# A change to a kernel

A Trainium2 kernel in raw Bass. Each change is traced through the code before it is run; then its result is given, and at the end why.

## The inputs

From the reference program:

~~~python
kernel_name = 'mk_adaln_d1_jaxref_r4_9c84b6'
~~~

The reference program's inputs, by name, type and shape:

~~~text
L0_attn_X: float32 [4, 512, 512]
L0_attn_W_in: float32 [1536, 512]
L0_attn_b_in: float32 [1536]
L0_attn_W_out: float32 [512, 512]
L0_attn_b_out: float32 [512]
L0_ffn_gate_w: float32 [64, 512]
L0_ffn_gu_w: float32 [64, 256, 512]
L0_ffn_dp_w: float32 [64, 512, 128]
L0_ffn_sh_gate_w: float32 [128, 512]
L0_ffn_sh_up_w: float32 [128, 512]
L0_ffn_sh_down_w: float32 [512, 128]
L0_ffn_sh_gate1_w: float32 [1, 512]
L0_c: float32 [4, 512]
L0_wmod: float32 [512, 3072]
~~~

## The kernel

This version passes the check below. Parts that the changes do not touch are left out, as marked.

~~~python
from contextlib import ExitStack
import numpy as np
import concourse.bass as bass
from concourse import mybir
ALU = mybir.AluOpType
ACT = mybir.ActivationFunctionType
F32 = mybir.dt.float32
BF16 = mybir.dt.bfloat16
I32 = mybir.dt.int32
U32 = mybir.dt.uint32
P = 128
BATCH = 4
SEQ = 512
D = 512
KC = D // P
TPB = SEQ // P
TOKENS = BATCH * SEQ
TILES = TOKENS // P
ROT = D // 2
HALF = ROT // 2
EXPERTS = 64
TOPK = 8
INNER = 128
EV = EXPERTS + 1
GU = 2 * INNER
WROW = KC * GU + D
WSLOTS = 4
SLOT_COLS = TOKENS // P
PAIRS = TOKENS * TOPK
XW = D + EXPERTS
EXPERT_TILES = TOKENS * TOPK // P + EXPERTS
PLAN = EXPERT_TILES + 8
ROUND = 8
AHEAD = 7
YBUFS = 4
# ... lines 36 to 47 stand in the diff
ROOT_GUESS = 1.8348545e-20
C_ID, C_TRI, C_TRI65, C_FLAT = 0, 128, 256, 256 + EV
CONSTS = C_FLAT + PLAN
# ... lines 51 to 56 stand in the diff
    def mark(self, ins):
        ins.then_inc(self.sem, 1)
        self.n += 1
        return self.start + self.n
def build(nc, x_in, w_in, b_col, b_row, w_out, b_out, gates, experts, c_t, w_mod, tables, rope_rows,
          rope_cols, out):
    slots = nc.dram_tensor("slot_table", [P * EXPERTS * SLOT_COLS, 1], I32)
    h2_rows = nc.dram_tensor("h2_rows", [TOKENS, XW], F32)
    y_rows = nc.dram_tensor("y_rows", [PAIRS, D], F32)
    h2t_kept = nc.dram_tensor("h2t_kept", [P, KC * SEQ], F32)
    mod_rows = nc.dram_tensor("mod_rows", [BATCH, NMOD * D], F32)
    ctx = ExitStack()
    with ctx:
        def sb(name, shape, dt=F32):
            return ctx.enter_context(nc.sbuf_tensor(name, shape, dt))
        def sem(name):
            return ctx.enter_context(nc.semaphore(name))
        x = sb("x", [P, TILES * D])
        front = sb("front", [P, KC * NMOD * D])
        region = [front[:, i * KC * D:(i + 1) * KC * D] for i in range(NMOD)]
# ... lines 77 to 87 left out
        wqkv = sb("wqkv", [P, KC * 3 * D])
        win = wqkv[:, :].rearrange("p (k e) -> p k e", k=KC)
# ... lines 90 to 105 left out
        ident = const[:, C_ID:C_ID + P]
# ... lines 107 to 111 left out
        pair = sb("pair", [P, TILES, TOPK], I32)
        first_row = sb("first_row", [P, EXPERTS], I32)
# ... lines 114 to 119 left out
        mean_var = sb("mean_var", [P, TILES, 2])
        rstd = sb("rstd", [P, TILES])
        shift = sb("shift", [P, TILES])
        std = sb("std", [P, TILES])
# ... lines 124 to 135 left out
        replaced = sb("replaced", [P, TPB, EXPERTS])
        mask = sb("mask", [P, TPB, EV], BF16)
        seen = sb("seen", [P, TPB + 1, EV], BF16)
        etop = sb("etop", [P, TPB, EXPERTS])
        wtok = sb("wtok", [P, TPB, EXPERTS])
# ... lines 141 to 144 left out
        gate_sh = sb("gate_sh", [P, TILES])
        rank_i = sb("rank_i", [P, TPB, EXPERTS], I32)
        rank_c = sb("rank_c", [P, TPB, EXPERTS], I32)
        key = sb("key", [P, TPB, EXPERTS])
        ktop = sb("ktop", [P, TILES, TOPK])
        spot = sb("spot", [P, TPB, TOPK], I32)
        spot_p = sb("spot_p", [P, TPB, TOPK], I32)
        spot_c = sb("spot_c", [P, TPB, TOPK], I32)
        place = [sb(f"place{i}", [P, TPB, TOPK], I32) for i in range(2)]
        arow = region[5][:, 0:D]
        count_f = sb("count_f", [EV, 1])
        count_i = sb("count_i", [EV, 1], I32)
        tiles_i = sb("tiles_i", [EV, 1], I32)
        tiles_f = sb("tiles_f", [EV, 1])
        col_step = sb("col_step", [EV, 1])
        cum = sb("cum", [EV, 1])
        past = sb("past", [EV, PLAN])
        plan_f = sb("plan_f", [1, 2, PLAN])
        plan = sb("plan", [1, 2, PLAN], I32)
        cum_i = sb("cum_i", [1, EV], I32)
        rounds_f = sb("rounds_f", [1, 1])
        rounds_i = sb("rounds_i", [1, 1], I32)
        xg = [front[:, i * XW:(i + 1) * XW] for i in range(ROUND)]
        gid = sb("gid", [P, ROUND], I32)
        sid = sb("sid", [P, ROUND], I32)
        wgt = sb("wgt", [P, ROUND])
# ... lines 171 to 181 stand in the diff
                 + [qcos[:, :], qsin[:, :], shared_act[:, :], shared_inter[:, :]]
                 + [shared_w[:, i * D:(i + 1) * D] for i in range(3)] + [region[5][:, i * D:(i + 1) * D] for i in (2, 3)])
        early = [early[k * TILES:(k + 1) * TILES] for k in range(EARLY)]
        assert all(len(e) == TILES for e in early)
        modr = [h2[0:BATCH, 0:3, :], h2T[0:BATCH, 0:3, :]]
        bout_r = h2[0:BATCH, 3, :]
# ... lines 188 to 194 stand in the diff
        s_cT = sem("s_cT")
        s_small = sem("s_small")
        s_wmod_part = [sem(f"s_wmod0_{k}") for k in range(KC)]
        s_wmod = [sem(f"s_wmod{i}") for i in range(NMOD)]
        s_x0 = sem("s_x0")
        s_x1 = sem("s_x1")
        s_xrest = sem("s_xrest")
        s_win = [sem("s_win_q"), sem("s_win_k"), sem("s_win_v")]
        s_att = sem("s_att")
        s_late = sem("s_late")
        s_modw = sem("s_modw")
        s_rows_a = sem("s_rows_a")
        s_rows_b = sem("s_rows_b")
        s_rows_g = sem("s_rows_g")
        s_prefill = sem("s_prefill")
        s_h2w = sem("s_h2w")
        s_kept = sem("s_kept")
        s_again = sem("s_again")
        s_scat = [sem("s_scat0"), sem("s_scat1")]
# ... lines 214 to 277 left out
        s_place = sem("s_place")
        s_cnt = sem("s_cnt")
        s_ntile = sem("s_ntile")
        s_cum = sem("s_cum")
        s_past = sem("s_past")
        s_flat = sem("s_flat")
        s_plan = sem("s_plan")
        s_w = sem("s_w")
        s_xg = [sem(f"s_xg{i}") for i in range(ROUND)]
        s_gid = sem("s_gid")
        s_sid = sem("s_sid")
        s_wgt = sem("s_wgt")
        s_T = sem("s_T")
        s_xT = sem("s_xT")
        s_G = sem("s_G")
        s_sl = sem("s_sl")
        s_in = sem("s_in")
        s_I = sem("s_I")
        s_iT = sem("s_iT")
# ... lines 297 to 305 stand in the diff
        s_pre = sem("s_pre")
        s_pool_sum = sem("s_pool_sum")
        s_row3 = sem("s_row3")
        s_out = sem("s_out")
        x_view = x_in.rearrange("(b i p) d -> b p i d", i=TPB, p=P)
        out_view = out.rearrange("(g p) d -> p g d", p=P)
        x_tiles = x[:, :].rearrange("p (g d) -> p g d", g=TILES)
        h2_view = h2_rows[:, 0:D].rearrange("(b i p) d -> b p i d", i=TPB, p=P)
        w_view = h2_rows[:, D:XW].rearrange("(b i p) e -> b p i e", i=TPB, p=P)
        y_view = y_rows[:, :].rearrange("(g p k) d -> g p k d", p=P, k=TOPK)
        def x_at(g):
            return x[:, bass.ds(g * D, D)]
        def mod_row(m, b):
            return mod_rows[b, m * D:(m + 1) * D].unsqueeze(0).to_broadcast([P, D])
        def apart(eng):
            eng.nop(nofuse=True)
        FIRST_TURN = (3, 5, 6, 7)
        LAST = BATCH - 1
        KEPT, HELD = 1, 2
# ... lines 325 to 329 left out
        HT = TPB // 2
        def finish_h2(eng, b, tiles=range(TPB)):
            eng.wait_ge(s_rows_b, 32 * (b + 1))
            eng.wait_ge(s_tpC, KC * (b + 1))
            for i in tiles:
                eng.tensor_tensor(h2[:, i, :], h2[:, i, :], rows_b[:, 0, :], ALU.mult).then_inc(s_h2m, 1)
                eng.wait_ge(s_h2m, TPB * b + i + 1)
                eng.tensor_tensor(h2[:, i, :], h2[:, i, :], rows_b[:, 1, :], ALU.add).then_inc(s_h2, 1)
        def rounds_used(eng):
            return eng.value_load(rounds_i[0:1, 0:1], min_val=0, max_val=ROUNDS - 1) + 1
        block = ctx.enter_context(nc.Block())
        @block.sync
        def _(sp):
# ... lines 343 to 345 left out
            sp.dma_start(x_tiles[:, 0:TPB, :], x_view[0]).then_inc(s_x0, 16)
# ... lines 347 to 369 left out
            def store_rows(half):
                sp.wait_ge(s_modr, half + 1)
                sp.dma_start(mod_rows[:, :].rearrange("b (m d) -> b m d", m=NMOD)[:, 3 * half:3 * half + 3, :],
                             modr[half]).then_inc(s_modw, 16)
                sp.wait_ge(s_modw, 16 * (half + 1))
            store_rows(0)
            load_rows_a(0)
            sp.dma_start(x_tiles[:, TPB:2 * TPB, :], x_view[1]).then_inc(s_x1, 16)
            for m in range(3, NMOD):
                load_wmod(m)
            for b in range(2, BATCH):
                sp.dma_start(x_tiles[:, b * TPB:(b + 1) * TPB, :], x_view[b]).then_inc(s_xrest, 16)
# ... lines 382 to 387 left out
            sp.dma_start(slots[:, :].rearrange("(p c) w -> p (c w)", p=P), tbl[:, 0:EXPERTS * SLOT_COLS]).then_inc(s_prefill, 16)
# ... lines 389 to 409 left out
            def load_w(e):
                slot = (e & (WSLOTS - 1)) * WROW
                sp.dma_start(wqkv[:, bass.ds(slot, WROW)], experts[bass.ds(e, 1)].rearrange("o p w -> (o p) w")).then_inc(s_w, 16)
# ... lines 413 to 431 left out
            picks_in(2)
            load_table(2)
            picks_in(3)
            for i in range(3, len(PARTS)):
                load_table(i)
            sp.wait_ge(s_plan, 2)
            def next_w(e):
                done = sp.value_load(cum_i[0:1, bass.ds(e - WSLOTS, 1)], min_val=1, max_val=EXPERT_TILES)
                sp.wait_ge(s_d, done)
                apart(sp)
                sp.wait_ge(s_w, 16 * e - 16)
                apart(sp)
                load_w(e)
            def all_landed(e):
                tiles = sp.value_load(cum_i[0:1, e:e + 1], min_val=e, max_val=EXPERT_TILES)
                for j, landed in enumerate(s_sc):
                    sp.wait_ge(landed, ((tiles + (YBUFS - 1 - j)) >> (YBUFS.bit_length() - 1)) * 16)
                    apart(sp)
            def read_early(k, groups):
# ... lines 451 to 458 stand in the diff
                next_w(e)
# ... lines 460 to 495 stand in the diff
            pool.iota(tbl[:, :], pattern=[[0, DUMMY_COL + 1]], base=PAIRS, channel_multiplier=0).then_inc(s_fill, 1)
            pool.iota(pair[:, :, :], pattern=[[P * TOPK, TILES], [1, TOPK]], base=0, channel_multiplier=TOPK).then_inc(s_fill, 1)
            pool.iota(first_row[:, :], pattern=[[TOKENS, EXPERTS]], base=0, channel_multiplier=0).then_inc(s_fill, 1)
            def put_pair(b, i, k, done):
                pool.indirect_dma_start(
                    out=slots[:, :], out_offset=bass.IndirectOffsetOnAxis(ap=place[b % 2][:, i, k:k + 1], axis=0),
                    in_=pair[:, b * TPB + i, k:k + 1], in_offset=None).then_inc(done, 16)
            def scatter(b, first, last):
                pool.wait_ge(s_place, b + 1)
                for n in range(first, last):
                    put_pair(b, n // TOPK, n % TOPK, s_scat[b % 2])
            def scatter_picks(i, tiles):
                for k in PICKS[i]:
                    for n in tiles:
                        put_pair(LAST, n, k, s_scat_last[i])
            def landed(b, n):
                pool.wait_ge(s_scat[b % 2], 16 * (TOPK * TPB * (b // 2) + n))
            pool.wait_ge(s_rows_a, 48)
            for i in range(TPB):
# ... lines 515 to 518 left out
                pool.tensor_tensor(x_at(i), x_at(i), rows_a[:, 2, :], ALU.add).then_inc(s_first_res, 1)
                pool.wait_ge(s_first_res, 2 * i + 2)
                pool.tensor_tensor(x_at(i), x_at(i), res_t, ALU.add).then_inc(s_res, 1)
# ... lines 522 to 532 left out
            def gather(t, s):
                if not (isinstance(t, int) and t < ROUND):
                    pool.wait_ge(s_T, t - ROUND + 1)
                    pool.wait_ge(s_wgt, t - ROUND + 1)
                apart(pool)
                pool.indirect_dma_start(
                    out=xg[s], out_offset=None, in_=h2_rows[:, :],
                    in_offset=bass.IndirectOffsetOnAxis(ap=gid[:, s:s + 1], axis=0),
                    bounds_check=TOKENS - 1, oob_is_err=False).then_inc(s_xg[s], 16)
            def put_rows(t, s):
                pool.wait_ge(s_sid, t + 1)
                pool.wait_ge(s_y, t + 1)
                apart(pool)
# ... lines 546 to 558 left out
            first_gathers(range(0, 3))
            pool.wait_ge(s_scat_last[0], 16 * TPB * len(PICKS[0]))
            scatter_picks(2, range(TPB))
            first_gathers(range(3, 5))
            pool.wait_ge(s_scat_last[1], 16 * TPB * len(PICKS[1]))
            scatter_picks(3, range(TPB))
            first_gathers(range(5, AHEAD))
            def round_pool(r):
                for s in range(ROUND):
                    for n in ([AHEAD, AHEAD + 1] if s == 0 else [s + AHEAD + 1] if s + 1 < ROUND else []):
                        pool.wait_ge(s_gid, r * ROUND + n + 1)
                        gather(r * ROUND + n, n % ROUND)
                    put_rows(r * ROUND + s, s)
            round_pool(0)
            used = rounds_used(pool)
            with pool.Fori(1, ROUNDS) as r:
                with pool.If(r < used):
                    round_pool(r)
            for n in range(AHEAD):
# ... lines 578 to 584 stand in the diff
            sc.wait_ge(s_cT, 16)
            sc.activation(silu_c[:, :], cT[:, :], ACT.Silu).then_inc(s_silu, 1)
            def norm1(b):
                sc.wait_ge(s_mv, b + 1)
                if b:
                    sc.wait_ge(s_tpA, KC * b)
                    sc.wait_ge(s_res, TPB * b)
                for i in range(TPB):
                    sc.activation(xn[:, i, :], x_at(b * TPB + i), ACT.Identity, bias=shift[:, b * TPB + i:b * TPB + i + 1],
                                  scale=rstd[:, b * TPB + i:b * TPB + i + 1]).then_inc(s_xn, 1)
            def turned_h(b, part=range(KC)):
                sc.wait_ge(s_modv, 1)
                if b:
                    sc.wait_ge(s_q, KC * b)
                for c in part:
                    sc.wait_ge(s_tpA, KC * b + c + 1)
                    at = c * BATCH + b
                    sc.activation(hT[:, c, :], bank[c % 2 if b else FIRST_TURN[c]][:, :], ACT.Identity, bias=firstc[:, at:at + 1],
                                  scale=firstc[:, KC * BATCH + at:KC * BATCH + at + 1]).then_inc(s_hT, 1)
# ... lines 604 to 613 left out
            def take_q(b, part=range(KC)):
# ... lines 615 to 618 left out
                for c in part:
# ... lines 620 to 629 left out
            def turned_h2(b, part=range(KC)):
# ... lines 631 to 636 left out
                for c in part:
# ... lines 638 to 706 left out
            def take_x(t, s):
                sc.wait_ge(s_T, t + 1)
# ... lines 709 to 716 left out
            def own_pairs(t, r, s):
                col = sc.value_load(plan[0:1, 0, bass.ds(t, 1)], min_val=0, max_val=DUMMY_COL)
# ... lines 719 to 721 left out
                e = ((col >> (SLOT_COLS.bit_length() - 1)) + (EXPERTS - 1)) & (EXPERTS - 1)
                sc.activation(wgt[:, s:s + 1], xg[s][:, bass.ds(e + D, 1)], ACT.Copy).then_inc(s_wgt, 1)
                sc.activation(sid[:, s:s + 1], tbl[:, bass.ds(col, 1)], ACT.Copy).then_inc(s_sid, 1)
            def round_act(r):
                for s in range(ROUND):
                    take_x(r * ROUND + s + 2, s + 2)
                    if not isinstance(r, int):
                        pass
                    elif s + 1 < ROUND:
                        sc.wait_ge(s_tbl[PART_OF_TILE[s]], 16)
                    else:
                        for i in range(3, len(PARTS)):
                            sc.wait_ge(s_tbl[i], 16)
                    own_pairs(r * ROUND + s, r, s)
                    silu(r * ROUND + s, s)
            take_x(0, 0)
            take_x(1, 1)
            sc.wait_ge(s_plan, 2)
            round_act(0)
            used = rounds_used(sc)
# ... lines 742 to 747 stand in the diff
                ve.wait_ge(t.sem, t.mark(ins))
            t0 = Tally(s_v)
            ve.memset(ones_bf[:, :], 1.0).then_inc(s_cst, 1)
            ve.memset(ones1[:, :], 1.0).then_inc(s_cst, 1)
            step(t0, ve.memset(heads[:, :], 0.0))
            for i in range(TPB):
                ve.memset(heads[i * QUAD:i * QUAD + 1, :], 1.0).then_inc(s_cst, 1)
            ve.memset(mask[:, :, 0:1], 1.0).then_inc(s_cst, 1)
            ve.memset(seen[:, TPB, :], 0.0).then_inc(s_cst, 1)
            def one_over_root(t, n, to, last, cols=slice(0, TPB)):
                step(t, ve.tensor_scalar(to.bitcast(I32), var[:, n, cols].bitcast(I32), 1, 0x7fffffff,
                                         ALU.logical_shift_right, ALU.bitwise_xor))
                step(t, ve.tensor_scalar(to, to, ROOT_GUESS, None, ALU.mult))
                for i in range(3):
                    step(t, ve.scalar_tensor_tensor(out=corr[:, n, cols], in0=to, scalar=-0.5, in1=to, op0=ALU.mult, op1=ALU.mult))
                    step(t, ve.tensor_tensor(corr[:, n, cols], corr[:, n, cols], var[:, n, cols], ALU.mult))
                    done = ve.scalar_tensor_tensor(out=to, in0=corr[:, n, cols], scalar=1.5, in1=to, op0=ALU.add, op1=ALU.mult)
                    if last is None or i < 2:
                        step(t, done)
                    else:
                        done.then_inc(last, 1)
# ... lines 769 to 773 left out
            def stats1(b, t=None, tiles=range(TPB)):
# ... lines 775 to 778 left out
                for i in range(TPB):
                    ve.wait_ge(s_vl, a - TPB + 1 + i)
                    apart(ve)
                    c = t.mark(ve.bn_aggr(mean_var[:, b * TPB + i, :], stats[:, i, :]))
                ve.wait_ge(s_vl, c)
                step(t, ve.tensor_scalar(var[:, 0, :], mean_var[:, at, 1], LN_EPS, None, ALU.add))
# ... lines 785 to 788 left out
            def residual(b, tiles=range(TPB)):
                for i in tiles:
# ... lines 791 to 795 left out
                    ve.scalar_tensor_tensor(out=res_t, in0=rows_a[:, 1, :], scalar=std[:, g:g + 1], in1=xn[:, i, :],
                                            op0=ALU.add, op1=ALU.mult).then_inc(s_pres, 1)
                    ve.wait_ge(s_pres, g - TPB + 1)
                    ve.scalar_tensor_tensor(out=x_at(g), in0=res_t, scalar=mean_var[:, g, 0:1], in1=rows_a[:, 2, :],
                                            op0=ALU.add, op1=ALU.add).then_inc(s_res, 1)
# ... lines 801 to 805 left out
            t0.mark(ve.tensor_copy(first[0], mod_bank[0]))
            step(t0, ve.tensor_scalar(first[1], mod_bank[1], 1.0, None, ALU.add))
# ... lines 808 to 810 left out
            def away_from_zero(m, to):
# ... lines 812 to 819 left out
                step(t0, ve.tensor_scalar(mod_t[2], mod_t[0], -1.0, None, ALU.add))
# ... lines 821 to 823 left out
            step(t0, ve.tensor_tensor(mod_t[0], bout_r, first[0], ALU.add))
            t0.mark(ve.tensor_tensor(modr[0][:, 1, :], modr[0][:, 0, :], first[1], ALU.mult))
# ... lines 826 to 829 left out
            def keys_values(b, tiles=range(TPB), between=None):
                for i in tiles:
# ... lines 832 to 836 left out
                    t.mark(ve.tensor_tensor(kb, bank[2][:, :], bias_kv[:, 0, :], ALU.add))
# ... lines 838 to 843 left out
                    step(t, ve.tensor_tensor(kb[:, 0:ROT], kb[:, 0:ROT], rope_t[:, 0:ROT], ALU.add))
# ... lines 845 to 848 left out
                    step(t, ve.tensor_tensor(vb, bank[3][:, :], bias_kv[:, 1, :], ALU.add))
# ... lines 850 to 853 left out
            def key_roots(b):
# ... lines 855 to 861 left out
                assert t.n == VA - 6 * TPB, t.n
            def rope_queries(b):
# ... lines 864 to 874 left out
                ve.tensor_tensor(qT[:, 1, :], qT[:, 1, :], rope_q[1], ALU.add).then_inc(s_qro, 1)
                assert t.n == VQ - 1, t.n
# ... lines 877 to 894 left out
            def spots(b, at, t):
                step(t, ve.tensor_scalar(spot[:, at, :], ktop[:, b * TPB:(b + 1) * TPB, :][:, at, :], -1.0, None, ALU.add))
# ... lines 897 to 899 left out
            def places(b):
# ... lines 901 to 906 left out
                step(t, ve.tensor_tensor(rank_c[:, :, :], rank_i[:, :, :],
                                         first_row[:, :].unsqueeze(1).to_broadcast([P, TPB, EXPERTS]), ALU.bitwise_or))
                ve.scalar_tensor_tensor(out=key[:, :, :], in0=rank_c[:, :, :], scalar=1.0, in1=mask[:, :, 1:EV],
                                        op0=ALU.add, op1=ALU.mult).then_inc(s_key, 1)
# ... lines 911 to 917 left out
                assert t.n == VD, t.n
            def weights(b):
# ... lines 920 to 926 left out
                step(t, ve.tensor_scalar(sh1[:, :], esh[:, :], 1.0, None, ALU.add))
                ve.reciprocal(gate_sh[:, b * TPB:(b + 1) * TPB], sh1[:, :]).then_inc(s_gate, 1)
                step(t, ve.reciprocal(rsum[:, :], esum[:, :]))
                ve.tensor_tensor(wtok[:, :, :], wtok[:, :, :], rsum[:, :].unsqueeze(2).to_broadcast([P, TPB, EXPERTS]),
                                 ALU.mult).then_inc(s_wt, 1)
            VB = 3 * TPB + 12
            def add_x(b, i, t=None):
# ... lines 934 to 940 left out
                step(t, ve.tensor_tensor(g, bank[4 + i % 2][:, :], g, ALU.add))
                ve.nop().then_inc(s_or, 1)
                step(t, ve.bn_stats(stats2[:, i, :], g))
                apart(ve)
                step(t, ve.bn_aggr(mean_var2[:, i, :], stats2[:, i, :]))
            def roots2(b):
                t = Tally(s_vb, VB * b + 3 * TPB)
                step(t, ve.tensor_scalar(var[:, 1, :], mean_var2[:, :, 1], LN_EPS, None, ALU.add))
# ... lines 949 to 951 left out
                assert t.n == VB - 3 * TPB
            def roots2_half(b, j, t):
                at = slice(HT * j, HT * j + HT)
                step(t, ve.tensor_scalar(var[:, 1, at], mean_var2[:, at, 1], LN_EPS, None, ALU.add))
# ... lines 956 to 958 left out
            def choose_half(b, j, t):
# ... lines 960 to 975 left out
                for i in range(TPB)[at]:
                    step(t, ve.tensor_tensor(seen[:, i + 1, :], seen[:, i, :], mask[:, i, :], ALU.add))
# ... lines 978 to 980 left out
            def places_half(b, j, t):
# ... lines 982 to 989 left out
                step(t, ve.tensor_tensor(rank_c[:, at, :], rank_i[:, at, :],
                                         first_row[:, :].unsqueeze(1).to_broadcast([P, HT, EXPERTS]), ALU.bitwise_or))
                ve.scalar_tensor_tensor(out=key[:, at, :], in0=rank_c[:, at, :], scalar=1.0, in1=mask[:, at, 1:EV],
                                        op0=ALU.add, op1=ALU.mult).then_inc(s_key, 1)
# ... lines 994 to 999 left out
            def choose(b):
# ... lines 1001 to 1008 left out
                apart(ve)
# ... lines 1010 to 1017 left out
                for i in range(TPB):
                    step(t, ve.tensor_tensor(seen[:, i + 1, :], seen[:, i, :], mask[:, i, :], ALU.add))
                    ve.nop().then_inc(s_mask, 1)
                assert t.n == VC, t.n
# ... lines 1022 to 1030 left out
            def shared_sum(b, tiles=range(TPB)):
                for i in tiles:
                    g = b * TPB + i
                    ve.wait_ge(s_shd, g + 1)
                    ve.scalar_tensor_tensor(out=x_at(g), in0=bank[down_banks[b][i]][:, :], scalar=gate_sh[:, g:g + 1],
                                            in1=x_at(g), op0=ALU.mult, op1=ALU.add).then_inc(s_sht, 1)
            def tokens(t, n):
                col = ve.value_load(plan[0:1, 0, bass.ds(t, 1)], min_val=0, max_val=DUMMY_COL)
                if not (isinstance(t, int) and t < ROUND):
                    ve.wait_ge(s_T, t - ROUND + 1)
# ... lines 1041 to 1056 left out
            t0.mark(ve.tensor_scalar(modr[1][:, 0, :], mod_bank[4], 1.0, None, ALU.add))
# ... lines 1058 to 1067 left out
            for b in range(BATCH):
# ... lines 1069 to 1094 left out
                else:
# ... lines 1096 to 1112 left out
                    step(t0, ve.tensor_scalar(count_f[:, :], count_i[:, :], float(P - 1), None, ALU.add))
# ... lines 1114 to 1118 left out
                    step(t0, ve.tensor_scalar(col_step[:, :], tiles_f[:, :], -1.0, float(SLOT_COLS), ALU.mult, ALU.add))
# ... lines 1120 to 1122 left out
                    t0.mark(ve.tensor_copy(cum_i[:, :], bank[6][0:1, 8:8 + EV]))
                    step(t0, ve.tensor_scalar(rounds_f[:, :], bank[6][0:1, 8 + EV - 1:8 + EV], -1.0, None, ALU.add))
# ... lines 1125 to 1129 left out
                    t0.mark(ve.tensor_tensor(plan_f[:, 0, :], bank[7][0:1, 0:PLAN], const[0:1, C_FLAT:C_FLAT + PLAN], ALU.add))
# ... lines 1131 to 1142 left out
                    ve.wait_ge(s_sht, TILES)
            def gated(t, s):
                ve.wait_ge(s_wgt, t + 1)
# ... lines 1146 to 1151 left out
            def take_y(t, r, s):
                ve.wait_ge(s_d, t + 1)
                if not (isinstance(t, int) and t < YBUFS):
                    ve.wait_ge(s_sc[s % YBUFS], 16 * (ROUND // YBUFS) * r + 16 * (s // YBUFS))
                ve.tensor_copy(yb[s % YBUFS], bank[4 + s % 2][:, :]).then_inc(s_y, 1)
            def take_inter(t, s):
                ve.wait_ge(s_I, t + 1)
                if not (isinstance(t, int) and t < 2):
                    ve.wait_ge(s_d, t - 1)
                ve.tensor_copy(iT[s % 2], bank[6 + s % 2][:, 0:P]).then_inc(s_iT, 1)
            LISTS = [(), (5,), (6,), (7, 8), (9, 10), (11, 12), (13,), (14,)]
            def first_lists(s):
                for n in LISTS[s]:
                    if n < AHEAD:
                        first_tokens([n])
                    else:
                        if n == AHEAD:
                            for i in range(3, len(PARTS)):
                                ve.wait_ge(s_tbl[i], 16)
                        tokens(n, n % ROUND)
            def round_ve(r):
                for s in range(ROUND):
                    t = r * ROUND + s
                    if isinstance(r, int):
                        first_lists(s)
                    else:
                        tokens(t + AHEAD, (s + AHEAD) % ROUND)
                    if not (isinstance(t, int) and t < 1):
                        take_inter(t - 1, (s - 1) % 2)
                    gated(t, s)
                    if not (isinstance(t, int) and t < 2):
                        take_y(t - 2, r if s >= 2 else r - 1, (s - 2) % ROUND)
            round_ve(0)
            used = rounds_used(ve)
            with ve.Fori(1, ROUNDS) as r:
                with ve.If(r < used):
                    round_ve(r)
            take_inter(used * ROUND - 1, ROUND - 1)
# ... lines 1190 to 1221 stand in the diff
            def modulate(m, chunks=range(KC)):
                for k in chunks:
                    if m == 0:
                        pe.wait_ge(s_wmod_part[k], 16)
                    elif k == 0:
                        pe.wait_ge(s_wmod[m], 16)
                    mm = pe.matmul(mod_bank[m], silu_c[:, k * BATCH:(k + 1) * BATCH], wmod[m][:, k, :],
                                   start=(k == 0), stop=(k == KC - 1), tile_position=(0, QUAD if m == 1 else 0))
                if k == KC - 1:
                    mm.then_inc(s_mod, 1)
            def modulate_side_by_side(ms):
                for m in ms:
                    pe.wait_ge(s_wmod[m], 16)
                for k in range(KC):
                    for m in ms:
                        q = (NMOD - 1 - m) * QUAD
                        mm = pe.matmul(mod_bank[m], silu_c[:, k * BATCH:(k + 1) * BATCH], wmod[m][:, k, :],
                                       start=(k == 0), stop=(k == KC - 1), tile_position=(0, q))
                        if k == KC - 1:
                            mm.then_inc(s_mod_late, 1)
# ... lines 1242 to 1247 left out
            for c in range(KC):
                for i in range(TPB):
                    if c == 0:
                        pe.wait_ge(s_xn, i + 1)
                    mm = pe.transpose(bank[FIRST_TURN[c]][:, i * P:(i + 1) * P], xn[:, i, c * P:(c + 1) * P], ident)
                mm.then_inc(s_tpA, 1)
            pe.wait_ge(s_first, 1)
            for m in range(2):
                for c in range(KC):
                    at = (m * KC + c) * BATCH
                    mm = pe.transpose(bank[2][:, at:at + BATCH], first[m][:, c * P:(c + 1) * P], ident[0:BATCH, 0:BATCH])
            mm.then_inc(s_modT, 1)
            modulate(2, range(2, KC))
            def turn_h(b, part=range(KC)):
                for c in part:
# ... lines 1263 to 1268 left out
                    for i in range(TPB):
                        if c == 0:
                            pe.wait_ge(s_xn, TPB * b + i + 1)
                        mm = pe.transpose(bank[c % 2][:, i * P:(i + 1) * P], xn[:, i, c * P:(c + 1) * P], ident)
                    mm.then_inc(s_tpA, 1)
            def keys_values(b, *groups):
# ... lines 1275 to 1278 left out
                for i, j in groups or [(i, j) for i in range(TPB) for j in range(2)]:
                    if i or b:
                        pe.wait_ge(s_kvr, 2 * TPB * b + 2 * (i - 1) + j + 1)
                    for k in range(KC):
                        if b == 0 and i == 0:
                            pe.wait_ge(s_hT, k + 1)
                        mm = pe.matmul(bank[2 + j][:, :], hT[:, k, i * P:(i + 1) * P],
                                       win[:, k, (j + 1) * D:(j + 2) * D], start=(k == 0), stop=(k == KC - 1))
                    mm.then_inc(s_kv, 1)
            def queries(b, part=range(KC)):
                for c in part:
# ... lines 1290 to 1293 left out
                    for k in range(KC):
                        mm = pe.matmul(bank[4 + c % 2][:, :], win[:, k, c * P:(c + 1) * P], hT[:, k, :],
                                       start=(k == 0), stop=(k == KC - 1))
                    mm.then_inc(s_q, 1)
            def sum_keys(b):
# ... lines 1299 to 1302 left out
                for i in range(TPB):
                    at = slice(i * QUAD, (i + 1) * QUAD)
                    mm = pe.matmul(bank[7][at, :], krn[:, i:i + 1].to_broadcast([P, QUAD]), kv[:, i, :], start=True, stop=True,
                                   tile_position=(0, i * QUAD))
                    mm.then_inc(s_ar, 1)
            def turn_sums(b):
# ... lines 1309 to 1314 left out
                for c in range(KC):
                    mm = pe.matmul(bank[6][:, c:c + 1], arow[:, c * P:(c + 1) * P], heads[:, :], start=True, stop=True)
                mm.then_inc(s_as, 1)
            def project(b, i):
# ... lines 1319 to 1324 left out
                for k in range(KC):
                    mm = pe.matmul(bank[4 + i % 2][:, :], qT[:, k, i * P:(i + 1) * P], woa[:, k, :],
                                   start=(k == 0), stop=(k == KC - 1))
                mm.then_inc(s_o, 1)
            def turn_h2(b, part=range(KC)):
# ... lines 1330 to 1333 left out
                for c in part:
                    if c >= 2:
                        pe.wait_ge(s_h2T, KC * b + c - 1)
                    for i in range(TPB):
                        mm = pe.transpose(bank[c % 2][:, i * P:(i + 1) * P], h2[:, i, c * P:(c + 1) * P], ident)
                    mm.then_inc(s_tpC, 1)
            def score(b):
# ... lines 1341 to 1344 left out
                for i in range(TPB):
                    for k in range(KC):
                        mm = pe.matmul(bank[7][:, i * EV:(i + 1) * EV], h2T[:, k, i * P:(i + 1) * P], gate_w[:, k, :],
                                       start=(k == 0), stop=(k == KC - 1))
                    mm.then_inc(s_g, 1)
            def turn_h2_half(b, j):
# ... lines 1351 to 1353 left out
                for c in range(KC):
                    for i in range(HT):
                        o = HT * P * (c % 2) + i * P
                        mm = pe.transpose(bank[c // 2][:, o:o + P], h2[:, HT * j + i, c * P:(c + 1) * P], ident)
                    if c % 2:
                        mm.then_inc(s_tpC, 1)
            def score_half(b, j):
# ... lines 1361 to 1363 left out
                for i in range(HT * j, HT * j + HT):
                    for k in range(KC):
                        mm = pe.matmul(bank[7][:, i * EV:(i + 1) * EV], xn[:, k, i * P:(i + 1) * P], gate_w[:, k, :],
                                       start=(k == 0), stop=(k == KC - 1))
                    mm.then_inc(s_g, 1)
            def shared_gate_up(b, halves=range(2)):
# ... lines 1370 to 1379 left out
                for j in halves:
                    for k in range(KC):
                        at = k * GU + j * INNER
                        mm = pe.matmul(bank[gate_banks[b] + j][:, :], shared_w[:, at:at + INNER], h2T_of[b][:, k, :],
                                       start=(k == 0), stop=(k == KC - 1))
                if j == 1:
                    mm.then_inc(s_shg, 1)
# ... lines 1387 to 1424 left out
            for m in range(2):
                for c in range(KC):
                    at = (m * KC + c) * BATCH
                    mm = pe.transpose(bank[0][:, at:at + BATCH], modr[1][:, m, c * P:(c + 1) * P], ident[0:BATCH, 0:BATCH])
            mm.then_inc(s_modT, 1)
# ... lines 1430 to 1482 left out
            def turn(t, r, s):
                pe.wait_ge(s_xg[s], 16 * (r + 1))
                if not (isinstance(t, int) and t < 2):
                    pe.wait_ge(s_xT, t - 1)
                for k in range(KC):
                    mm = pe.transpose(bank[s % 2][:, k * P:(k + 1) * P], xg[s][:, k * P:(k + 1) * P], ident)
                mm.then_inc(s_T, 1)
            def gate_up(t, s, w):
                for k in range(KC):
                    mm = pe.matmul(bank[2 + s % 2][:, 0:GU], xT[s % 4][:, k, :], wqkv[:, bass.ds(w + k * GU, GU)],
                                   start=(k == 0), stop=(k == KC - 1))
                mm.then_inc(s_G, 1)
            def down(t, s, w):
                pe.wait_ge(s_iT, t + 1)
                if not (isinstance(t, int) and t < 2):
                    pe.wait_ge(s_y, t - 1)
                pe.matmul(bank[4 + s % 2][:, :], iT[s % 2], wqkv[:, bass.ds(w + KC * GU, D)],
                          start=True, stop=True).then_inc(s_d, 1)
            def turn_inter(t, s):
# ... lines 1502 to 1504 left out
                pe.transpose(bank[6 + s % 2][:, 0:P], inter[s % 2], ident).then_inc(s_I, 1)
            kept = [pe.alloc_register(n) for n in ("pe_last_but_one_at", "pe_last_at", "pe_next_at", "pe_next_loads")]
            def expert_of(t):
                e = pe.value_load(plan[0:1, 1, bass.ds(t, 1)], min_val=1, max_val=EXPERTS)
                return (e & (WSLOTS - 1)) * WROW, e * 16
            def round_pe(r):
                again = not isinstance(r, int)
                w, loaded = {}, {}
                if again:
                    for i in range(3):
                        w[i - 2] = pe.snap(kept[i], min_val=0, max_val=(WSLOTS - 1) * WROW)
                    loaded[0] = pe.snap(kept[3], min_val=16, max_val=16 * EXPERTS)
                else:
                    w[0], loaded[0] = expert_of(r * ROUND)
                for s in range(ROUND):
# ... lines 1520 to 1526 left out
                    w[s + 1], loaded[s + 1] = expert_of(t + 1)
                    if not again and s == 1:
                        pe.wait_ge(s_sht, TILES)
                    if again or t >= 1:
                        turn_inter(t - 1, (s - 1) % 2)
                    if again or t >= 2:
                        down(t - 2, (s - 2) % 2, w[s - 2])
                for i in range(3):
                    pe.reg_mov(kept[i], w[ROUND - 2 + i])
                pe.reg_mov(kept[3], loaded[ROUND])
            pe.wait_ge(s_plan, 2)
            pe.wait_ge(s_shi, BATCH)
            turn(0, 0, 0)
            turn(1, 0, 1)
            round_pe(0)
            used = rounds_used(pe)
            with pe.Fori(1, ROUNDS) as r:
                with pe.If(r < used):
                    round_pe(r)
            end = used * ROUND
# ... lines 1547 to 1566 stand in the diff
    c[:, C_TRI:C_TRI + P] = np.triu(np.ones((P, P)), 1)
    c[:EV, C_TRI65:C_TRI65 + EV] = np.triu(np.ones((EV, EV)))
    c[:, C_FLAT:C_FLAT + PLAN] = np.arange(PLAN)
    inv = (1.0 / np.float32(10000.0) ** (np.arange(0, ROT, 2, dtype=np.float32) / np.float32(ROT))).astype(np.float32)
    freqs = np.arange(SEQ, dtype=np.float32)[:, None] * inv[None, :]
    cos = np.cos(freqs.astype(np.float64)).astype(np.float32)
    sin = np.sin(freqs.astype(np.float64)).astype(np.float32)
    by_row = lambda a: np.ascontiguousarray(a.reshape(TPB, P, ROT).transpose(1, 0, 2))
    rows = np.stack([by_row(np.concatenate([cos, cos], 1)), by_row(np.concatenate([-sin, sin], 1))])
    cols = np.ascontiguousarray(np.stack([cos.T, sin.T]))
    return c, rows, cols
def _layout(i):
    g = {n: np.asarray(a) for n, a in i.items()}
    order = np.concatenate([np.arange(0, ROT, 2), np.arange(1, ROT, 2), np.arange(ROT, D)])
    qkv = np.concatenate([order, D + order, 2 * D + order])
    chunks = lambda a: np.ascontiguousarray(a.reshape(KC, P, -1).transpose(1, 0, 2))
    w_in = chunks(g["L0_attn_W_in"][qkv].T)
    b_in = g["L0_attn_b_in"][qkv]
    w_out = chunks(g["L0_attn_W_out"].T[order])
    gates = chunks(np.concatenate([g["L0_ffn_sh_gate1_w"], g["L0_ffn_gate_w"]]).T)
# ... lines 1587 to 1599 left out
def kernel(**inputs):
# ... lines 1601 to 1604 left out
    for name, a in _layout(inputs).items():
        arrays[f"in_{name}"] = a
        args.append(nc.dram_tensor(f"in_{name}", a.shape, mybir.dt.from_np(a.dtype), kind="ExternalInput").ap())
# ... lines 1608 to 1611 left out
~~~

## The check

Each version is built for the chip and then run in the instruction-level simulator with its race detector on. The run must end, and the outputs must be finite and agree with the reference within bounds. A version can fail by a data race, a semaphore race, a deadlock, NaN or inf, wrong values, a read of memory that it has not written, or a refusal by the build. The simulator fills memory that was never written with NaN and refuses most reads of bytes that still belong to an earlier tile.

## Change 1, to the kernel above

~~~diff
--- before.py
+++ after.py
@@ -36,12 +36,12 @@
 ROUNDS = EXPERT_TILES // ROUND
 assert AHEAD <= ROUND == PLAN - EXPERT_TILES
 DUMMY_COL = EV * SLOT_COLS
-BACK = 5
-SOON = 2
-FIRST_SUMS = 2 * BACK
+HALVES = 10
+AHEAD_HALVES = HALVES - 1
+FIRST_ROWS = 8
 EARLY = 2
 LATE = TOPK - EARLY
-BY_PE = 4
+HALF_ROWS = LATE // 2
 NMOD = 6
 LN_EPS = 1e-5
 NEG = -3.0e38
@@ -51,6 +51,14 @@
 PICKS = [(7, 6, 5), (4, 3), (2, 1), (0,)]
 PARTS = [(1, 4), (4, 6), (6, 8), (8, 27), (27, 46), (46, EXPERTS + 1)]
 PART_OF_TILE = [0, 0, 0, 1, 1, 2, 2, 5]
+LOWER, UPPER = 1, 0
+READS = [(LOWER, g) for g in range(AHEAD_HALVES)] + [(UPPER, 0)]
+for g in range(1, TILES):
+    READS.append((UPPER, g))
+    if AHEAD_HALVES + g - 1 < TILES:
+        READS.append((LOWER, AHEAD_HALVES + g - 1))
+READ_AT = {half: n for n, half in enumerate(READS)}
+assert len(READ_AT) == 2 * TILES
 class Tally:
     def __init__(self, sem, start=0):
         self.sem, self.start, self.n = sem, start, 0
@@ -171,11 +179,9 @@
         xT = [h2T[:, i, :].rearrange("p (k t) -> p k t", k=KC) for i in range(4)]
         act, inter, iT = ([region[5][:, (2 * j + i) * P:(2 * j + i + 1) * P] for i in range(2)] for j in range(3))
         yb = [region[4][:, i * D:(i + 1) * D] for i in range(YBUFS)]
-        back_at = [((0, 1, 2), (9, 10, 11)), ((3, 4, 5), (12, 13, 14)), ((6, 7, 8), (23, 24, 25)),
-                   ((16, 17, 18), (26, 27, 28)), ((20, 21, 22), (29, 30, 31))]
-        back_half = [[(wqkv if h[0] >= 20 else front)[:, (h[0] % 20) * D:(h[0] % 20 + LATE // 2) * D]
-                      .rearrange("p (k d) -> p k d", k=LATE // 2) for h in halves] for halves in back_at]
-        back = [[half[:, k, :] for half in halves for k in range(LATE // 2)] for halves in back_half]
+        half_at = [9, 12, 23, 26, 29, 3, 0, 6, 20, 16]
+        half_rows = [(wqkv if a >= 20 else front)[:, (a % 20) * D:(a % 20 + HALF_ROWS) * D].rearrange("p (k d) -> p k d", k=HALF_ROWS)
+                     for a in half_at]
         early = ([wo[:, i, :] for i in range(4)] + [xn[:, i, :] for i in range(4)] + [h2[:, i, :] for i in range(4)]
                  + [rows_a[:, i, :] for i in range(3)] + [rows_b[:, i, :] for i in range(2)] + [bias_kv[:, i, :] for i in range(2)]
                  + [r[:, 2 * i:2 * i + 2, :].rearrange("p a c -> p (a c)") for r in (kcos, ksin) for i in range(2)]
@@ -188,7 +194,7 @@
         first = [h2T[0:BATCH, 3, :], shared_inter[0:BATCH, :]]
         mod_t = [shared_w[0:BATCH, i * D:(i + 1) * D] for i in range(3)]
         bank = [ctx.enter_context(nc.psum_tensor(f"bank{i}", [P, 512], F32)) for i in range(8)]
-        sum_bank = [bank[i] for i in (0, 1, 2, 3, 6)]
+        sum_bank = [bank[i] for i in (0, 1, 2, 3, 6, 7, 4, 5)]
         QUAD = P // TPB
         mod_bank = [bank[0][0:BATCH, :], bank[1][QUAD:QUAD + BATCH, :], bank[4][0:BATCH, :]] + [bank[6][q * QUAD:q * QUAD + BATCH, :] for q in (2, 1, 0)]
         s_const = sem("s_const")
@@ -297,9 +303,9 @@
         s_d = sem("s_d")
         s_y = sem("s_y")
         s_sc = [sem(f"s_sc{i}") for i in range(YBUFS)]
-        s_fl = [[sem(f"s_fl{i}a"), sem(f"s_fl{i}b")] for i in range(BACK)]
+        s_half = [sem(f"s_half{i}") for i in range(HALVES)]
         s_early = [sem(f"s_early{k}") for k in range(EARLY)]
-        s_esum = sem("s_esum")
+        s_taken = sem("s_taken")
         s_ft = sem("s_ft")
         s_fm = sem("s_fm")
         s_fo = sem("s_fo")
@@ -451,8 +457,19 @@
                 all_landed(EXPERTS - (TOPK - 1 - k))
                 for g in groups:
                     sp.dma_start(early[k][g], y_view[g, :, TOPK - 1 - k, :]).then_inc(s_early[k], 16)
-            def read_back(g, h):
-                sp.dma_start(back_half[g % BACK][h], y_view[g, :, h * LATE // 2:(h + 1) * LATE // 2, :]).then_inc(s_fl[g % BACK][h], 16)
+            def read_half(n):
+                h, g = READS[n]
+                sp.dma_start(half_rows[n % HALVES], y_view[g, :, h * HALF_ROWS:(h + 1) * HALF_ROWS, :]).then_inc(s_half[n % HALVES], 16)
+            def through_down(e):
+                done = sp.value_load(cum_i[0:1, e:e + 1], min_val=1, max_val=EXPERT_TILES)
+                sp.wait_ge(s_d, done)
+                apart(sp)
+            def through_gathered(used, first, last):
+                sp.wait_ge(s_wgt, used * ROUND + last + 1 - ROUND)
+                apart(sp)
+                for s in range(first, min(last + 1, AHEAD)):
+                    sp.wait_ge(s_xg[s], used * 16 + 16)
+                    apart(sp)
             with sp.Fori(WSLOTS + 1, EXPERTS - 3) as e:
                 next_w(e)
             for e in range(EXPERTS - 3, EV):
@@ -460,36 +477,36 @@
                 n = e - (EXPERTS - 3)
                 read_early(n // 2, range(TILES // 2 * (n % 2), TILES // 2 * (n % 2 + 1)))
             all_landed(EXPERTS - LATE // 2)
-            for g in range(3):
-                read_back(g, 1)
-            for g in range(3, BACK):
-                done = sp.value_load(cum_i[0:1, EXPERTS - BACK + g:EXPERTS - BACK + g + 1], min_val=1, max_val=EXPERT_TILES)
-                sp.wait_ge(s_d, done)
-                apart(sp)
-                read_back(g, 1)
-            def refill_second(g):
-                sp.wait_ge(s_row3, g - BACK + 1)
-                sp.wait_ge(s_pre, g - BACK + 1)
-                read_back(g, 1)
+            for n in range(3):
+                read_half(n)
+            used = rounds_used(sp)
+            through_down(EXPERTS - 2)
+            read_half(3)
+            through_down(EXPERTS - 1)
+            read_half(4)
+            through_gathered(used, 2, 5)
+            read_half(5)
+            sp.wait_ge(s_T, used * ROUND + 2)
+            apart(sp)
+            through_gathered(used, 0, 2)
+            read_half(6)
+            through_gathered(used, 5, 7)
+            read_half(7)
+            through_down(EXPERTS)
             sp.wait_ge(s_w, 16 * EXPERTS)
-            for g in range(BACK, BACK + SOON):
-                refill_second(g)
-            used = rounds_used(sp)
+            read_half(8)
             for landed in s_sc:
                 sp.wait_ge(landed, used * (16 * ROUND // YBUFS))
             apart(sp)
-            for g in range(BACK):
-                read_back(g, 0)
-                if 1 <= g <= BACK - SOON:
-                    refill_second(BACK + SOON + g - 1)
-            for g in range(TILES):
-                if g + BACK < TILES:
+            read_half(9)
+            for n in range(HALVES, len(READS)):
+                h, g = READS[n - HALVES]
+                if h == LOWER:
+                    sp.wait_ge(s_row3, g + 1)
+                    sp.wait_ge(s_pre, g + 1)
+                else:
                     sp.wait_ge(s_ft, g + 1)
-                    read_back(g + BACK, 0)
-                    if g >= BACK:
-                        refill_second(g + BACK)
-                sp.wait_ge(s_fo, g + 1)
-                sp.dma_start(out_view[:, g:g + 1, :], x_tiles[:, g:g + 1, :]).then_inc(s_out, 16)
+                read_half(n)
             sp.wait_ge(s_out, 16 * TILES)
         @block.gpsimd
         def _(pool):
@@ -578,7 +595,8 @@
                 pool.wait_ge(s_xg[n], used * 16 + 16)
             for k in range(EARLY):
                 pool.wait_ge(s_early[k], 16 * TILES)
-            for g in range(FIRST_SUMS, TILES):
+            for g in range(TILES):
+                pool.wait_ge(s_pre, g + 1)
                 pool.tensor_tensor(early[0][g], early[0][g], early[1][g], ALU.add).then_inc(s_pool_sum, 1)
         @block.scalar
         def _(sc):
@@ -742,6 +760,9 @@
             with sc.Fori(1, ROUNDS) as r:
                 with sc.If(r < used):
                     round_act(r)
+            for g in range(TILES):
+                sc.wait_ge(s_fo, g + 1)
+                sc.dma_start(out_view[:, g:g + 1, :], x_tiles[:, g:g + 1, :]).then_inc(s_out, 16)
         @block.vector
         def _(ve):
             def step(t, ins):
@@ -1190,32 +1211,25 @@
             take_y(used * ROUND - 2, used - 1, ROUND - 2)
             take_y(used * ROUND - 1, used - 1, ROUND - 1)
             tf = Tally(s_fm)
-            def late_pair(g, into):
-                part = back[g % BACK]
-                ve.wait_ge(s_fl[g % BACK][1], 16 * (g // BACK + 1))
-                step(tf, ve.tensor_tensor(part[4], part[4], part[5], ALU.add))
-                ve.tensor_tensor(into[g], into[g], part[4], ALU.add).then_inc(s_pre, 1)
-            def early_pair(g):
-                ve.tensor_tensor(early[0][g], early[0][g], early[1][g], ALU.add).then_inc(s_esum, 1)
+            def lower_pair(g):
+                n = READ_AT[LOWER, g]
+                part = half_rows[n % HALVES]
+                ve.wait_ge(s_half[n % HALVES], 16 * (n // HALVES + 1))
+                step(tf, ve.tensor_tensor(part[:, 1, :], part[:, 1, :], part[:, 2, :], ALU.add))
+                ve.tensor_tensor(early[1][g], early[1][g], part[:, 1, :], ALU.add).then_inc(s_pre, 1)
             for k in range(EARLY):
                 ve.wait_ge(s_early[k], 16 * TILES)
-            for g in range(BACK):
-                late_pair(g, early[1])
-            ve.wait_ge(s_pre, BACK)
-            for g in range(FIRST_SUMS):
-                early_pair(g)
+            for g in range(AHEAD_HALVES):
+                lower_pair(g)
             for g in range(TILES):
-                if g < FIRST_SUMS:
-                    ve.wait_ge(s_esum, g + 1)
-                else:
-                    ve.wait_ge(s_pool_sum, g - FIRST_SUMS + 1)
-                if g >= BACK:
-                    late_pair(g, early[0])
-                    ve.wait_ge(s_pre, g + 1)
+                ve.wait_ge(s_pool_sum, g + 1)
                 ve.wait_ge(s_ft, g + 1)
-                step(tf, ve.tensor_tensor(early[0][g], early[0][g], sum_bank[g % BACK][:, :], ALU.add))
+                ve.tensor_tensor(early[0][g], early[0][g], sum_bank[g % FIRST_ROWS][:, :], ALU.add).then_inc(s_taken, 1)
+                ve.wait_ge(s_taken, g + 1)
                 step(tf, ve.tensor_tensor(early[0][g], early[0][g], rows_g[:, g // TPB, :], ALU.mult))
                 ve.tensor_tensor(x_at(g), x_at(g), early[0][g], ALU.add).then_inc(s_fo, 1)
+                if AHEAD_HALVES + g < TILES:
+                    lower_pair(AHEAD_HALVES + g)
         @block.tensor
         def _(pe):
             pe.wait_ge(s_silu, 1)
@@ -1547,20 +1561,29 @@
             turn_inter(end - 1, 1)
             for n in range(2):
                 down(end - 2 + n, n, pe.snap(kept[n], min_val=0, max_val=(WSLOTS - 1) * WROW))
-            def late_row(g, k):
-                pe.wait_ge(s_fl[g % BACK][k // (LATE // 2)], 16 * (g // BACK + 1))
-                return pe.matmul(sum_bank[g % BACK][:, :], ident, back[g % BACK][k], start=(k == BY_PE - 1), stop=(k == BY_PE - 2))
+            def first_row(g):
+                n = READ_AT[LOWER, g]
+                if g >= FIRST_ROWS:
+                    pe.wait_ge(s_taken, g - FIRST_ROWS + 1)
+                pe.wait_ge(s_half[n % HALVES], 16 * (n // HALVES + 1))
+                pe.matmul(sum_bank[g % FIRST_ROWS][:, :], ident, half_rows[n % HALVES][:, 0, :], start=True, stop=False).then_inc(s_row3, 1)
+            def upper_rows(g):
+                n = READ_AT[UPPER, g]
+                pe.wait_ge(s_half[n % HALVES], 16 * (n // HALVES + 1))
+                for k in range(HALF_ROWS):
+                    mm = pe.matmul(sum_bank[g % FIRST_ROWS][:, :], ident, half_rows[n % HALVES][:, k, :], start=False, stop=(k == HALF_ROWS - 1))
+                mm.then_inc(s_ft, 1)
             pe.wait_ge(s_xT, end + 2)
             apart(pe)
-            for g in range(BACK):
-                late_row(g, BY_PE - 1).then_inc(s_row3, 1)
+            for g in range(FIRST_ROWS):
+                if g == FIRST_ROWS - 2:
+                    pe.wait_ge(s_y, end)
+                    apart(pe)
+                first_row(g)
             for g in range(TILES):
-                if g >= BACK:
-                    pe.wait_ge(s_fo, g - BACK + 1)
-                    late_row(g, BY_PE - 1).then_inc(s_row3, 1)
-                for k in range(BY_PE - 2):
-                    late_row(g, k)
-                late_row(g, BY_PE - 2).then_inc(s_ft, 1)
+                upper_rows(g)
+                if 1 <= g and g + FIRST_ROWS - 1 < TILES:
+                    first_row(g + FIRST_ROWS - 1)
 def _constants():
     c = np.zeros((P, CONSTS), np.float32)
     c[:, C_ID:C_ID + P] = np.eye(P)
~~~

### Trace

1. Hunks, in order.
 - Constants: `BACK`, `SOON`, `FIRST_SUMS`, `BY_PE` go; `HALVES=10`, `AHEAD_HALVES=9`, `FIRST_ROWS=8`, `HALF_ROWS=3` arrive.
 - `READS`/`READ_AT`: an order for 32 half reads.
 - `half_at`/`half_rows`: ten buffers of 3·D columns in `front` and `wqkv`.
 - `sum_bank` grows to banks 0,1,2,3,6,7,4,5.
 - Semaphores: `s_half[10]` and `s_taken` replace `s_fl` and `s_esum`.
 - sync: `read_half`, `through_down`, `through_gathered`, new read schedule; output stores leave.
 - gpsimd: all 16 early sums, each after `s_pre`.
 - scalar: output DMAs after `s_fo`.
 - vector: `lower_pair`, sums with `s_taken`.
 - tensor: `first_row`, `upper_rows`.

2. `READS` by hand: n=0..8 are L0..L8, n=9 U0, 10 U1, 11 L9, 12 U2, 13 L10, ... 22 U7, 23 L15, 24 U8, ... 31 U15. That is 32 entries, agreeing with the assert.

3. Can the refill loop deadlock? n=10 waits for L0 (`s_row3`≥1, `s_pre`≥1). n=18 (U5) waits for L8: `s_row3`≥9 comes from `first_row(8)`, which tensor issues after `upper_rows(1)`, fed by n=10, and after `s_taken`≥1. Taken 1 needs `s_ft` 1 (n=9) and `s_pool_sum` 1. n=21 waits for L9: `first_row(9)` follows `upper_rows(2)` (n=12), and `lower_pair(9)` runs after vector's g=0. n=25 waits for L11: `first_row(11)` follows `upper_rows(4)` (n=16). n=31 waits for L14: `first_row(14)` follows `upper_rows(7)` (n=22). Every need points at an earlier read, so no cycle appears.

4. Can an `s_half` wait be met by a wrong increment? Slot n%10 is refilled only after both consumers of a lower half, or the one consumer of an upper half, have signalled completion. Value 16·(n//10+1) can come only from the intended DMA. `if h == LOWER` with both waits closes it.

5. Pool and vector: `lower_pair` writes `early[1][g]` and raises `s_pre`; pool waits `s_pre, g + 1`, then writes `early[0][g]` and raises `s_pool_sum`; vector waits for that. Both engines waited for `s_early`. The operands are SBUF on gpsimd, so legal. Ordered.

6. PSUM: `first_row(0..5)` use banks 0,1,2,3,6,7. Tensor waited for `s_xT` end+2 (banks 0,1), and the last `down` waited for `s_iT` end, which covers banks 6,7 and, through the gated inter product, banks 2,3. Banks 4,5 come at g=6,7, after `pe.wait_ge(s_y, end)`. Reuse at g=8 waits for `s_taken` 1. Each bank holds one open group with `start=True` on its first matmul, matching the first_mm rule of the Trainium skill's PSUM page. Closed.

7. Are the rows read already in DRAM? LOWER is k=3..5. The early reads pair k with `all_landed(EXPERTS - k)`: k=3 needs 61, and `all_landed(EXPERTS - LATE // 2)` is 61. UPPER waits for all of `s_sc`. Closed.

8. Gather buffers. `xg[s]` is 576 columns wide, 0..4607 in total. n=5 writes columns 1536..3071, touching slots 2..5; n=6 writes 0..1535, slots 0..2; n=7 writes 3072..4607, slots 5..7. The final gathers are tiles end..end+6, so slots 0..6 reach `used * 16 + 16`, matching `min(last + 1, AHEAD)`. Scalar's last use of slot s raises `s_wgt` to end-8+s+1, the value awaited. Its preceding `take_x` of tile t+2 waited for `s_T` t+3, so tensor's read of that slot is covered. Slots 0 and 1 have the extra turns, covered by `s_T` end+2. Closed.

9. Weight slots. `WROW` = 4·256+512 = 1536 = 3·D. `half_at` 23, 26, 29, 20 are weight slots 1, 2, 3, 0. n=2 uses slot 1, whose last expert is 61, covered by `all_landed(61)`. n=3 uses slot 2, expert 62, after `through_down(62)`. n=4 uses slot 3, expert 63, after `through_down(63)`. n=8 uses slot 0, expert 64, after `through_down(EXPERTS)` and `s_w`.

10. Is `s_d` ≥ `cum_i[64]` the end of all reads of slot 0? `cum_i` copies `bank[6][0:1, 8:8 + EV]`, so its last entry is the total T of tiles. `rounds_f` starts from the same element minus 1, and the rounds run ROUND=8 tiles each, so end = 8·ceil(T/8). Tiles T..end-1 are padding but still run in full: `round_pe` has no guard within a round, and each calls `down`, which reads `wqkv[:, bass.ds(w + KC * GU, D)]`.

11. Which slot do padding tiles use? `expert_of` gives `(e & 3) * WROW` with e between 1 and 64; the plan clipping lines are left out. The before version writes slots 1, 2 and 3 (columns 23.., 26.., 29..) before the last rounds end, and passes. If padding ran on those slots it would meet those writes. It wrote slot 0 (columns 20..22) only after every `s_sc` reached its final value. A count of experts already passed, capped at 64, likewise gives slot 0.

12. Example: T=157, end=160. Before n=8, `through_gathered(used, 5, 7)` waits for `s_wgt` ≥ 160, which implies `s_T` ≥ 162, so tensor has reached tile 159's step. It does not imply `down(158)` or `down(159)`. `through_down(64)` waits only for `s_d` ≥ 157, that is tiles 0..156. `read_half(8)` then writes `wqkv` columns 0..1535 while `down(159)` reads 1024..1535. No printed wait orders that DMA after `down(159)`. The final `s_sc` waits would, but they stand after `read_half(8)`, guarding only n=9.

13. When is this harmless? Only if T is a multiple of 8, where `s_d` ≥ T equals end. With 64 data-dependent tile counts that is about one case in eight. Padding results go at most to dummy rows, so the values would probably stay right; the unordered write and read remain.

14. Remaining: n=9 writes `front` 16..18 over `yb` after all scatters landed. `first_row` as a function is local to the tensor block; the int32 tensor of that name is used in gpsimd and vector. Scalar's output DMA waits for `s_fo`, and sync waits for `s_out` 256. Both fine.

15. Weighing: the refill graph, banks and gather slots hold. The one fault is n=8 entering weight slot 0 after T downs rather than end downs. It depends on padding existing and on its expert being 64; the first is likely, and the second follows from how the before version avoids slot 0. The forecast is a data race on `wqkv` between sync's DMA and tensor's trailing `down`.

Verdict before the run: it fails with a data race (chance of passing: 24 in 100).

### Result

The version failed with a data race.

~~~text
RaceCondition: Single-core race (core 0)
WRITE(wqkv) without proper synchronization with prior op READ(wqkv) which is PE instruction #2213, but this WRITE is only synchronized with PE instructions through #2210. The current op is SDMA packets on HWDGE queue of SP (qSPDynamicHW) engines 0,1,2,3,4,5,6,7,8,9,10,11,12,13,14,15 (#175 on engine 0).
Prior Instruction I-6755 :  PE Matmult out=[dt.float32@bank5_set:[[512, 128], [1, 512]]] in=[dt.float32@wqkv_set:R[PE_tmp_6753][[6144, 128], [1, 512]], dt.float32@front_set+10880:[[12288, 128], [1, 128]]] start_tensor_calc=True stop_tensor_calc=True tile_size=(128, 128) tile_position=(0, 0)  update:S[s_d]++1
Current Instruction I-576 :  SP DMACopy wait:S[s_w]>=1024 out=[dt.float32@wqkv_set:[[6144, 128], [1, 1536]]] in=[dt.float32@y_rows_set+4195840:[[4096, 128], [1, 1536]]] queue=qSPDynamicHW mode=Copy oob_is_err=True cce_op=AluOpType.bypass single_packet=False ant_dge_precooked=True  update:S[s_half8]+=16
~~~

## Trying a fix

Step 12 found it. Message: the SP DMA that adds 16 to `s_half8` is `read_half(8)`; PE #2213, a trailing `down` raising `s_d`, still reads `wqkv`, while `through_down(EXPERTS)` reaches only #2210. The wait must count every `down`, padding included: `used * ROUND`.

~~~diff
--- before.py
+++ after.py
@@ -493,5 +493,6 @@
             through_gathered(used, 5, 7)
             read_half(7)
-            through_down(EXPERTS)
+            sp.wait_ge(s_d, used * ROUND)
+            apart(sp)
             sp.wait_ge(s_w, 16 * EXPERTS)
             read_half(8)
~~~

Each tile of every round run raises `s_d` once, so `used * ROUND` is its final count, and PE order puts all weight reads before it. No `down` depends on a half read, so no deadlock arises. Slots 1 to 3 keep their waits, which hold if padding stays on expert 64, as is likely. A second race that the first one hid, among the refills or the gather slots, is the remaining risk; it looks small. Chance of passing: 88 in 100.

The patched version passed the check.

The pass confirms that awaiting the last `down` orders the read into slot 0, and no second race showed in the patched version, which was not run on a chip. The wait cures the fault at the level that `end` sets, and gives up the overlap of `read_half(8)` with the padding downs. The forecast's expert 64 for padding was a marked guess at left-out lines, which the run fits but does not show.

## Why change 1 failed

The rule comes from the message: a DMA that overwrites a buffer must be ordered after every earlier read of the bytes it writes; the counts come from the code. Before the change, entries 20 to 22 of `back_at` (`wqkv` columns 0 to 1535) were written only behind the final `s_sc` waits, which stand for all tiles run. On a chip the overlap is equally unordered, but can spoil only padding tiles; where their rows go is left out, so harm is unsettled (not run).

The trace in hindsight. Steps 10 and 12 decided it. Step 12 has one false phrase, that the `s_sc` waits stand "guarding only n=9": sync issues every later read behind them, so they precede n=9 to 31. That does not touch the finding. Step 11 rested on left-out plan lines and inferred slot 0 for padding from the earlier version; the reported pair on `wqkv` supports it, and so does the pass of the patched version, which leaves the waits for slots 1 to 3 as they were. Step 13's "about one case in eight" is an estimate, and its "dummy rows" rest on left-out lines; the runs settle neither. Step 12's T=157 was an example, and the real T is not shown. Step 15 named one fault, and the patched version showed no other.

To carry over. When a DMA is moved ahead of the end of a loop that runs in whole rounds, check that its wait counts the padded trips (`used * ROUND`) and not only the real work items, for every buffer that padding trips still read.
